# A change to a kernel

A Trainium2 kernel in Tile. Each change is traced through the code before it is run; then its result is given, and at the end why.

## The inputs

From the reference program:

~~~python
kernel_name = 'mk_cond_seq_d2_seqx_r2_9f001e'
~~~

The reference program's inputs, by name, type and shape:

~~~text
x: float32 [8, 512, 512]
cond_1024: float32 [8, 512]
mask_BxSxSx11_ik0: int32 [8, 512, 512, 11]
L0_cond_W_self: float32 [512, 1024]
L0_cond_b_self: float32 [512]
L0_cond_w_bias: float32 [11]
L0_cond_b_bias: float32 []
L0_cond_Wq: float32 [2, 512, 512]
L0_cond_bq: float32 [2, 512]
L0_cond_Wk: float32 [2, 512, 512]
L0_cond_bk: float32 [2, 512]
L0_cond_Wout: float32 [2, 16, 32, 512]
L0_cond_bout: float32 [2, 512]
L1_cond_ln_g: float32 [512]
L1_cond_ln_b: float32 [512]
L1_cond_Wg: float32 [512, 512]
L1_cond_bg: float32 [512]
L1_cond_Wb: float32 [512, 512]
L1_cond_bb: float32 [512]
L1_cond_Wqkv: float32 [1536, 512]
L1_cond_bqkv: float32 [1536]
L1_cond_Wp: float32 [512, 512]
L1_cond_bp: float32 [512]
L1_cond_W1: float32 [2048, 512]
L1_cond_b1: float32 [2048]
L1_cond_W2: float32 [512, 2048]
L1_cond_b2: float32 [512]
~~~

## The kernel

This version passes the check below. Parts that the changes do not touch are left out, as marked.

~~~python
import math
from contextlib import ExitStack
import concourse.bass as bass
import concourse.tile as tile
from concourse import mybir
from concourse.masks import make_identity
from concourse._compat import with_exitstack
F32 = mybir.dt.float32
BF16 = mybir.dt.bfloat16
I32 = mybir.dt.int32
AF = mybir.ActivationFunctionType
ALU = mybir.AluOpType
AX = mybir.AxisListType
PSUM = bass.MemoryType.PSUM
DRAM = bass.MemoryType.DRAM
B, N, F = 8, 512, 512
P = 128
C = N // P
H = 16
DH = F // H
HG = H // 4
NG = 20
D2 = 2 * NG
HM = H * D2
KB = HM // P
L = 11
BH = B // 2
MH = BH * NG
BIG = 9000000000000000.0
EPS = 1e-05
COLS = ["bk0", "bk1", "bq0", "bq1", "b_self", "b_q", "b_k", "b_v"]
GATE_VECS = ["bg", "bb", "ln_g", "ln_b"]
ROW_BP, ROW_BOUT = 0, 1
@with_exitstack
def graph_then_self_attention(ctx: ExitStack, tc: tile.TileContext, x, x_t, near, near_t, labels, w_self_t, wq, wk_t,
                              wout_t, wg_t, wb_t, wqkv_t, wp_t, cols, gate_vecs, rows, out):
    nc = tc.nc
    def blocks(ap):
        return ap.rearrange("(c p) f -> p c f", p=P)
    const = ctx.enter_context(tc.tile_pool(name="const", bufs=1))
    dram = ctx.enter_context(tc.tile_pool(name="dram", bufs=1, space=DRAM))
    ident = const.tile([P, P], F32, name="ident")
    make_identity(nc, ident)
    nv = len(COLS) * C
    vec = const.tile([P, nv + C * DH + L + 1], F32, name="vec")
# ... lines 46 to 48 left out
    minus_half = const.tile([P, C], F32, name="minus_half")
    nc.vector.memset(minus_half, -0.5)
    gates_t = const.tile([P, 2, C, B], F32, name="gates_t")
    gates = dram.tile([B, 2, F], F32, name="gates")
    mid = dram.tile([B, N, F], F32, name="mid")
    q_d = dram.tile([B, HM], F32, name="q_d")
    vo_d = dram.tile([B, 2, NG, F], F32, name="vo_d")
    wring = ctx.enter_context(tc.tile_pool(name="wring", bufs=4))
    xp = ctx.enter_context(tc.tile_pool(name="xp", bufs=3))
    turned = ctx.enter_context(tc.tile_pool(name="turned", bufs=2))
    feat = ctx.enter_context(tc.tile_pool(name="feat", bufs=1))
    kv = ctx.enter_context(tc.tile_pool(name="kv", bufs=2))
    qk0 = ctx.enter_context(tc.tile_pool(name="qk0", bufs=1))
    small = ctx.enter_context(tc.tile_pool(name="small", bufs=4))
    att_scale = 1.0 / math.sqrt(F)
    W1 = []
    def weight(name, src):
        t = wring.tile([P, C, F], F32, tag="w", name=name)
        nc.sync.dma_start(t, blocks(src))
        return t
    XQ, Z, HT, Q, K, V, AO, GATE, STATS, PAIRS = {}, {}, {}, {}, {}, {}, {}, {}, {}, {}
    def statistics(src, name):
        st = small.tile([P, 6], F32, tag="st", name=f"st_{name}")
        nc.vector.bn_stats(st, src)
        mv = small.tile([P, 2], F32, tag="mv", name=f"mv_{name}")
        nc.vector.bn_aggr(mv, st)
        nc.vector.tensor_scalar(mv[:, 1:2], mv[:, 1:2], EPS, None, ALU.add)
        nc.gpsimd.tensor_tensor(mv[:, 1:2], mv[:, 1:2], minus_half[:, 0:1], ALU.pow)
        STATS[name] = mv
    def fetch(b):
        XQ[b] = xp.tile([P, C, F], F32, tag="x", name=f"xq_{b}")
        nc.sync.dma_start(XQ[b], blocks(mid[b]))
    def norm_stats(b, c, src=None):
        statistics((src or XQ[b])[:, c, :], f"{b}_{c}")
    def norm(b, c, src=None):
        if c == 0:
            Z[b] = turned.tile([P, C, F], F32, tag="turned", name=f"z_{b}")
        mv = STATS[f"{b}_{c}"]
        nc.vector.tensor_scalar(Z[b][:, c, :], (src or XQ[b])[:, c, :], mv[:, 0:1], mv[:, 1:2], ALU.subtract, ALU.mult)
    def bias(b, c):
        nc.gpsimd.tensor_tensor(XQ[b][:, c, :], XQ[b][:, c, :], bp_bc, ALU.add)
    def turn(b, f):
        if f == 0:
            pool = turned if b == 1 else feat
            HT[b] = pool.tile([P, C, N], F32, tag="turned" if b == 1 else "feat", name=f"ht_{b}")
        pz = bank(f"pz_{b}_{f}")
        for c in range(C):
            nc.tensor.transpose(pz[:, c * P:(c + 1) * P], Z[b][:, c, f * P:(f + 1) * P], ident)
        factor, term = (gates_t[:, i, f, b:b + 1] for i in range(2))
        nc.scalar.activation(HT[b][:, f, :], pz, AF.Identity, bias=term, scale=factor)
    class Group:
        def __init__(self, name, stationary, moving, after):
            self.name, self.stationary, self.moving, self.after = name, stationary, moving, after
        def half(self, n):
            if n == 0:
                self.out = bank(self.name)
            for k in (2 * n, 2 * n + 1):
                nc.tensor.matmul(self.out, self.stationary(k), self.moving(k), start=(k == 0), stop=(k == C - 1))
            if n == 1:
                self.after(self.out)
    def q_or_k(i, f):
        def after(out):
            if f == 0:
                dst = qk0.tile([P, N], F32, tag="qk"[i], name=f"{'qk'[i]}_0_0")
            else:
                if f < 3:
                    PAIRS[i, 0, f // 2] = qkp.tile([P, 2, N], F32, tag="qk"[i], name=f"{'qk'[i]}_0_pair_{f // 2}")
# ... lines 116 to 119 left out
            else:
                nc.vector.tensor_scalar(dst, out, b_col, None, ALU.add)
            (Q, K)[i][0, f] = dst
        return Group(f"pqk_0_{i}_{f}", lambda k: W1[i][:, k, f * P:(f + 1) * P], lambda k: HT[0][:, k, :], after)
    def value(c):
        def after(out):
            if c == 0:
                V[0] = kv.tile([P, C, HM], F32, tag="kv", name="v_0")[:, :, 0:F]
            nc.scalar.copy(V[0][:, c, :], out)
        return Group(f"pv1_0_{c}", lambda k: HT[0][:, k, c * P:(c + 1) * P], lambda k: W1[2][:, k, :], after)
    M = F // 2
    def quarter(t, p, q):
        return t[:, 2 * p:2 * p + 2, M * q:M * (q + 1)]
    with ExitStack() as l0:
        w0 = l0.enter_context(tc.tile_pool(name="w0", bufs=1))
        two = l0.enter_context(tc.tile_pool(name="two", bufs=2))
        three = l0.enter_context(tc.tile_pool(name="three", bufs=3))
        pro = l0.enter_context(tc.tile_pool(name="pro", bufs=1))
        feat01 = l0.enter_context(tc.tile_pool(name="feat01", bufs=1))
        ps = l0.enter_context(tc.tile_pool(name="ps0", bufs=4, space=PSUM))
        ps_p = l0.enter_context(tc.tile_pool(name="ps_p", bufs=2, space=PSUM))
        l0.enter_context(tc.manual_schedule())
        def bank(name):
            return ps.tile([P, 512], F32, tag="bank", name=name)
        def pair(name):
            return ps_p.tile([P, 2, 512], F32, tag="pair", name=name)
        vtk = three.tile([P, C, 2 * MH], F32, tag="t", name="vtk")
        ws = w0.tile([P, C, F], F32, name="ws")
# ... lines 148 to 151 left out
        zeros = two.tile([P, N], F32, tag="live", name="zeros")[:, 0:2 * P]
# ... lines 153 to 156 left out
        WO = [xp.tile([P, C, F], F32, tag="x", name="wo_0"), feat.tile([P, C, F], F32, tag="feat", name="wo_1")]
        X = {}
        def load_x(b):
            X[b] = xp.tile([P, C, F], F32, tag="x", name=f"x_{b}")
            nc.sync.dma_start(X[b], blocks(x[b]))
        VT, LIVE, SF, QR = {}, {}, {}, {}
        def load_vt(b):
            VT[b] = turned.tile([P, C, N], F32, tag="turned", name=f"vt_{b}")
            for cut in (slice(0, 2), slice(2, C)) if b == 0 else (slice(0, C),):
                nc.sync.dma_start(VT[b][:, cut], blocks(x_t[b])[:, cut])
        load_vt(0)
        wc = weight("wc", w_self_t[F:2 * F, :])
        x_kv = wring.tile([MH, 2, F], F32, tag="w", name="x_kv")
        nc.sync.dma_start(x_kv, near.rearrange("i m f -> m i f"))
        load_x(0)
        def room(name):
            return w0.tile([P, 3 * C * HM], F32, tag="kq3", name=name)
        WK = {}
        for d in range(2):
            WK[d] = weight(f"wk{d}", wk_t[d])
        gate_vec = pro.tile([P, len(GATE_VECS), P], F32, name="gate_vec")
        head = pro.tile([P, 4], F32, name="head")
# ... lines 179 to 181 left out
        MASK, ADD, LABELS = {}, {}, {}
        nothing = pro.tile([P, 1], F32, name="nothing")
        nc.vector.memset(nothing, 0.0)
        def load_labels(b, halves=(0, 1)):
            for i in halves:
                LABELS[b, i] = two.tile([P, 2, D2 * L], I32, tag="labels", name=f"labels_{b}_{i}")
                nc.sync.dma_start(LABELS[b, i], labels[b, i * N // 2:(i + 1) * N // 2, :].rearrange("(c p) m -> p c m", p=P))
        def edges(b, c, halves=(0, 1)):
            if c == 0 and 0 in halves:
                MASK[b] = two.tile([P, C, D2], F32, tag="mask", name=f"mask_{b}")
                ADD[b] = two.tile([P, C, D2], F32, tag="add", name=f"add_{b}")
            src = LABELS[b, c // 2][:, c % 2, :].rearrange("p (m l) -> p m l", l=L)
            weighted = src.bitcast(F32)
            total = two.tile([P, D2], F32, tag="total", name=f"total_{b}_{c}_{halves[0]}")
            if 0 in halves:
                nc.vector.tensor_reduce(total, src, AX.X, ALU.add)
                nc.vector.tensor_tensor(MASK[b][:, c, :], total, nothing.to_broadcast([P, D2]), ALU.is_gt)
            if 1 not in halves:
                return
            nc.vector.tensor_tensor(weighted, src, edge_bc[:, None, 0:L].to_broadcast([P, D2, L]), ALU.mult)
            nc.vector.tensor_reduce(total, weighted, AX.X, ALU.add)
            nc.vector.tensor_tensor(ADD[b][:, c, :], total, edge_bc[:, L:L + 1].to_broadcast([P, D2]), ALU.add)
        def far_away(b):
            far = two.tile([P, C, D2], F32, tag="far", bufs=1, name=f"far_{b}")
            nc.vector.tensor_scalar(far, MASK[b], 1.0, BIG, ALU.subtract, ALU.mult)
            nc.vector.tensor_tensor(ADD[b], ADD[b], far, ALU.add)
        vo = w0.tile([P, 2, KB, P], F32, name="vo")
        nc.gpsimd.memset(vo, 0.0)
        def by_cond(out, w):
            for k in range(C):
                for j in range(4):
                    nc.tensor.matmul(out[DH * j:DH * (j + 1), :], cond_sb[:, k, :], w[:, k, j * P:(j + 1) * P],
                                     start=(k == 0), stop=(k == C - 1))
        def to_columns(src):
            return src.rearrange("p (j r) -> p j r", j=4)[:, :, 0:B]
        LT = {}
        def live_sums(b):
            sums = two.tile([P, C], F32, tag="sums", name=f"sums_{b}")
            for c in range(C):
                nc.scalar.activation(X[b][:, c, :], X[b][:, c, :], AF.Copy, accum_out=sums[:, c:c + 1])
            LT[b] = two.tile([P, C], F32, tag="lt", name=f"lt_{b}")
            nc.vector.tensor_scalar(LT[b], sums, 0.0, None, ALU.not_equal)
        def live_of(b):
            pl = bank(f"pl_{b}") if b else pair("pl_0")[:, 0, :]
            for c in range(C):
                nc.tensor.transpose(pl[:, c * P:(c + 1) * P], LT[b][:, c:c + 1].to_broadcast([P, P]), ident)
            LIVE[b] = two.tile([P, N], F32, tag="live", name=f"live_{b}")
            nc.scalar.copy(LIVE[b], pl)
        def self_feat_main(b, blocks_of_f):
            if 0 in blocks_of_f:
                pool, tag = (feat, "feat") if b % 3 == 2 else (feat01, f"feat{b % 3}")
                SF[b] = pool.tile([P, C, N], F32, tag=tag, name=f"sf_{b}")
            psf = {f: bank(f"psf_{b}_{f}") for f in blocks_of_f}
            for k in range(C):
                for f in blocks_of_f:
                    nc.tensor.matmul(psf[f], ws[:, k, f * P:(f + 1) * P], VT[b][:, k, :], start=(k == 0), stop=(k == C - 1))
            return psf
        def self_feat_rest(b, psf):
            for f in psf:
                o = SF[b][:, f, :]
                nc.scalar.activation(o, LIVE[b], AF.Identity, bias=col["b_self"][:, f:f + 1], scale=cond_c[:, f, b:b + 1])
                nc.vector.tensor_tensor(o, psf[f], o, ALU.add)
        def self_feat(b, blocks_of_f):
            self_feat_rest(b, self_feat_main(b, blocks_of_f))
        parts = l0.enter_context(tc.tile_pool(name="parts", bufs=1))
        SA, TB, Y0, TO_ADD0 = {}, {}, {}, []
        def a0(p, q):
            return quarter(ws, q, p)
        def weight_sums0(n):
            SA[n] = a0(1, 0) if n == 2 else parts.tile([P, 2, M], F32, name=f"s{n + 1}_self")
            x0, x1, how = ((a0(1, 0), a0(1, 1), ALU.add), (SA.get(0), a0(0, 0), ALU.subtract),
                           (a0(0, 0), a0(1, 0), ALU.subtract), (a0(0, 1), SA.get(1), ALU.subtract))[n]
            nc.vector.tensor_tensor(SA[n], x0, x1, how)
        def turned_sums(b, n):
            B11, B12, B21, B22 = (quarter(VT[b], p, q) for p in range(2) for q in range(2))
            TB[n] = {0: B12, 3: B21}.get(n) or parts.tile([P, 2, M], F32, tag=f"t{n}", name=f"ts{n + 1}_{b}")
            x0, x1 = ((B12, B11), (B22, TB.get(0)), (B22, B12), (B21, TB.get(1)))[n]
            nc.gpsimd.tensor_tensor(TB[n], x0, x1, ALU.subtract)
        def self_feat_product(b, n):
            if n == 1:
                pool, tag = (feat, "feat") if b % 3 == 2 else (feat01, f"feat{b % 3}")
                SF[b] = pool.tile([P, C, N], F32, tag=tag, name=f"sf_{b}")
            a = {1: lambda: a0(0, 0), 2: lambda: a0(0, 1), 3: lambda: SA[3], 4: lambda: a0(1, 1), 5: lambda: SA[0],
                 6: lambda: SA[1], 7: lambda: SA[2]}[n]()
            t = {1: lambda: quarter(VT[b], 0, 0), 2: lambda: quarter(VT[b], 1, 0), 3: lambda: quarter(VT[b], 1, 1),
                 4: lambda: TB[3], 5: lambda: TB[0], 6: lambda: TB[1], 7: lambda: TB[2]}[n]()
            o = bank(f"psf_{b}_p{n}").rearrange("p (m n) -> p m n", m=2)
            for m in range(2):
                for k in range(2):
                    nc.tensor.matmul(o[:, m, :], a[:, k, m * P:(m + 1) * P], t[:, k, :], start=(k == 0), stop=(k == 1))
            if n in (1, 6, 7):
                less = Y0.get(b)
                Y0[b] = parts.tile([P, 2, M], F32, tag="y", bufs=2, name=f"ys{n}_{b}")
                if n == 1:
                    nc.scalar.copy(Y0[b], o)
                    for f in range(C):
                        nc.scalar.activation(SF[b][:, f, :], LIVE[b], AF.Identity, bias=col["b_self"][:, f:f + 1],
                                             scale=cond_c[:, f, b:b + 1])
                else:
                    nc.vector.tensor_tensor(Y0[b], o, less, ALU.add)
                for p, q in {1: ((0, 0),), 6: ((0, 1),), 7: ((1, 0), (1, 1))}[n]:
                    TO_ADD0.append((quarter(SF[b], p, q), Y0[b]))
            for p, q in {2: ((0, 0),), 3: ((0, 1),), 4: ((1, 0),), 5: ((1, 1), (0, 1))}.get(n, ()):
                nc.vector.tensor_tensor(quarter(SF[b], p, q), o, quarter(SF[b], p, q), ALU.add)
        def q_row(b):
            QR[b] = two.tile([P, HM], F32, tag="q_row", name=f"q_row_{b}")
            nc.sync.dma_start(QR[b], q_d[b].partition_broadcast(P))
        sums_kv = pro.tile([MH, 2], F32, name="sums_kv")
        sfk = pro.tile([P, C, 2 * MH], F32, name="sfk")
        psk = [pair(f"psk_{i}") for i in range(2)]
        for k in range(C):
            for f in range(C):
                o = psk[f // 2][:, f % 2, :2 * MH]
                nc.tensor.matmul(o, ws[:, k, f * P:(f + 1) * P], vtk[:, k, :], start=(k == 0), stop=(k == C - 1))
        load_labels(0)
        BOUT = []
        for d in range(2):
            nc.sync.dma_start(WO[d], blocks(wout_t[d]))
            t = (three if d else two).tile([P, KB, P], F32, tag="t" if d else "wt", name=f"bout_{d}")
            BOUT.append(t.rearrange("p i n -> p (i n)")[:MH, :F])
            nc.sync.dma_start(BOUT[d], rows[ROW_BOUT + d].partition_broadcast(MH))
        scale = 1.0 / math.sqrt(DH)
        bks = pro.tile([P, 2, HG], F32, name="bks")
        bqh = pro.tile([P, 2, HG, 4], F32, name="bqh")
        for d in range(2):
            nc.vector.tensor_scalar(bks[:, d, :], col[f"bk{d}"], scale, None, ALU.mult)
            for g in range(HG):
                nc.vector.tensor_scalar(bqh[:, d, g, :], head, col[f"bq{d}"][:, g:g + 1], None, ALU.mult)
        first = self_feat_main(0, (0,))
        pcw = bank("pcw")
        by_cond(pcw[:, 2 * MH:2 * MH + P], wc)
        cond_r = two.tile([P, KB, P], F32, tag="wt", name="cond_r")[:, 0, :]
        nc.vector.tensor_copy(cond_r, pcw[:, 2 * MH:2 * MH + P])
        nc.vector.tensor_reduce(sums_kv, x_kv, AX.X, ALU.add)
        nc.vector.tensor_scalar(sums_kv, sums_kv, 0.0, None, ALU.not_equal)
        live_sums(0)
        WQ = {(d, 0): weight(f"wq{d}_0", wq[d]) for d in range(2)}
        nc.sync.dma_start(gate_vec, gate_vecs)
        load_x(1)
        first.update(self_feat_main(0, (1,)))
        for i in range(2):
            nc.tensor.transpose(pcw[:, i * MH:(i + 1) * MH], sums_kv[:, i:i + 1].to_broadcast([MH, P]), ident[:MH, :MH])
        nc.tensor.transpose(pcw[:, 2 * MH:2 * MH + P], cond_r, ident)
        cond_c = pro.tile([P, C, B], F32, name="cond_c")
        nc.vector.tensor_copy(cond_c, to_columns(pcw[:, 2 * MH:2 * MH + P]))
        nc.vector.tensor_tensor(sfk.rearrange("p f (b m) -> p f b m", b=B),
                                pcw[:, None, 0:2 * MH].rearrange("p o (b m) -> p o b m", b=B).to_broadcast([P, C, B, NG]),
                                cond_c.unsqueeze(3).to_broadcast([P, C, B, NG]), ALU.mult)
        for f in range(C):
            nc.vector.scalar_tensor_tensor(sfk[:, f, :], psk[f // 2][:, f % 2, :2 * MH], col["b_self"][:, f:f + 1], sfk[:, f, :],
                                           ALU.add, ALU.add)
        first.update(self_feat_main(0, (2,)))
        live_of(0)
        self_feat_rest(0, first)
        self_feat(0, (3,))
        for c in range(C):
            edges(0, c)
        far_away(0)
        load_vt(1)
        load_labels(1)
        kt = pro.tile([P, 2, HG, 2 * MH], F32, name="kt")
        made = kv.tile([P, C, HM], F32, tag="kv", name="made").rearrange("p c m -> p (c m)")
        nk = B * HG * D2
        kqb = made[:4, 0:nk]
        for d in range(2):
            for g2 in range(2):
                pk = pair(f"pk_{d}_{g2}")
                for g in (2 * g2, 2 * g2 + 1):
                    o = pk[:, g % 2, :2 * MH]
                    for k in range(C):
                        nc.tensor.matmul(o, WK[d][:, k, g * P:(g + 1) * P], sfk[:, k, :], start=(k == 0), stop=(k == C - 1))
                for g in (2 * g2, 2 * g2 + 1):
                    o = pk[:, g % 2, :2 * MH]
                    nc.scalar.activation(kt[:, d, g, :], o, AF.Identity, bias=bks[:, d, g:g + 1], scale=scale)
        for d in range(2):
            pb = pair(f"pb_{d}")
            for g in range(HG):
                nc.tensor.matmul(pb[:4, g // 2, (g % 2) * 2 * MH:(g % 2 + 1) * 2 * MH], bqh[:, d, g, :], kt[:, d, g, :],
                                 start=True, stop=True)
            for g in range(HG):
                nc.scalar.copy(kqb.rearrange("p (b g e) -> p b g e", b=B, g=HG)[:, :, g, d * NG:(d + 1) * NG],
                               pb[:4, g // 2, (g % 2) * 2 * MH:(g % 2 + 1) * 2 * MH].rearrange("p (b m) -> p b m", b=B))
        for j in range(4):
            nc.sync.dma_start(q_d.rearrange("b (g j e) -> b g j e", g=HG, j=4)[:, :, j, :].unsqueeze(0),
                              kqb[j:j + 1, :].rearrange("p (b g e) -> p b g e", b=B, g=HG))
        for b in range(2):
            q_row(b)
        KQ = {}
        def keys(half, f, d):
            if f == 0 and d == 0:
                most = room(f"kq3_{half}").rearrange("p (b f e) -> p b f e", b=3, f=C)
                last = kv.tile([P, C, HM], F32, tag="kv", name=f"kq1_{half}")
                for i in range(3):
                    KQ[BH * half + i] = most[:, i]
                KQ[BH * half + 3] = last
                KQ[half, "most"] = most
            most, last = KQ[half, "most"], KQ[BH * half + 3]
            name = f"pq_{half}_{f}_{d}"
            pq = [bank(f"{name}_{j}") for j in range(4)] if d and half else [t[:, j] for t in (pair(name), pair(f"{name}_")) for j in range(2)]
            for g in range(HG):
                for j in range(4):
                    on = slice(DH * j, DH * (j + 1))
                    nc.tensor.matmul(pq[j][:, g * MH:(g + 1) * MH], WQ[d, half][on, g, f * P:(f + 1) * P],
                                     kt[on, d, g, half * MH:(half + 1) * MH], start=True, stop=True)
            for j in range(4):
                src = pq[j][:, :HG * MH].rearrange("p (g b m) -> p g b m", g=HG, b=BH)
                copy = nc.scalar.copy if j % 2 else nc.vector.tensor_copy
                copy(most[:, :, f, :].rearrange("p b (g j e) -> p g j b e", g=HG, j=4)[:, :, j, :, d * NG:(d + 1) * NG],
                     src[:, :, 0:3, :])
                copy(last[:, f, :].rearrange("p (g j e) -> p g j e", g=HG, j=4)[:, :, j, d * NG:(d + 1) * NG],
                     src[:, :, 3, :])
        PW = {}
        def out_weights(d, half, ks):
            if 0 in ks:
                PW[d, half] = bank(f"pw_{d}_{half}")
            pw = PW[d, half]
            for k in ks:
                nc.tensor.matmul(pw[:MH, :], sfk[:, k, half * MH:(half + 1) * MH], WO[d][:, k, :], start=(k == 0), stop=(k == C - 1))
            if C - 1 not in ks:
                return
            vot = BOUT[d] if half else (three if d else two).tile([P, KB, P], F32, tag="t" if d else "wt", name=f"vot_{d}").rearrange(
                "p i n -> p (i n)")[:MH, :F]
            nc.vector.tensor_tensor(vot, pw[:MH, :], BOUT[d], ALU.add)
            for b in range(BH):
                nc.sync.dma_start(vo_d[BH * half + b, d], vot[NG * b:NG * (b + 1), :])
        def load_vo(b):
            src = vo_d[b].rearrange("d m f -> (d m) f")
            for h in range(H):
                r, end = h * D2, (h + 1) * D2
                while r < end:
                    i = r // P
                    to = min(end, (i + 1) * P)
                    at = DH * h - 96 * i
                    nc.sync.dma_start(vo[r - i * P:to - i * P, b % 2, i, at:at + DH],
                                      src[r - h * D2:to - h * D2, DH * h:DH * (h + 1)])
                    r = to
        T, WT = {}, {}
        def scores0(b, c):
            cut = slice(c * P, (c + 1) * P)
            pss = pair(f"pss_{b}_{c}")
            for i in range(2):
                on = slice(i * HM // 2, (i + 1) * HM // 2)
                o = pss[:, i, :HM // 2]
                for k in range(C):
                    nc.tensor.matmul(o, SF[b][:, k, cut], KQ[b][:, k, on], start=(k == 0), stop=(k == C - 1))
            t = three.tile([P, H, D2], F32, tag="t", name=f"t_{b}_{c}")
            nh = H // 2
            for i in range(2):
                nc.vector.tensor_tensor(t[:, i * nh:(i + 1) * nh], pss[:, i, :HM // 2].rearrange("p (h e) -> p h e", h=nh),
                                        QR[b][:, i * HM // 2:(i + 1) * HM // 2].rearrange("p (h e) -> p h e", h=nh), ALU.add)
            nc.gpsimd.tensor_tensor(t, t, MASK[b][:, c, None].to_broadcast([P, H, D2]), ALU.mult)
            T[b, c] = t
        def add_edges(b, c, engine=nc.gpsimd):
            engine.tensor_tensor(T[b, c], T[b, c], ADD[b][:, c, None].to_broadcast([P, H, D2]), ALU.add)
        def less_top(b, c):
            t = T[b, c]
            tv = t.rearrange("p h (d m) -> p (h d) m", d=2)
            top = three.tile([P, 2 * H, 1], F32, tag="top", name=f"top_{b}_{c}")
            nc.vector.tensor_reduce(top, tv, AX.X, ALU.max)
            nc.gpsimd.tensor_tensor(tv, tv, top.to_broadcast([P, 2 * H, NG]), ALU.subtract)
        def normalize0(b, c):
            nc.scalar.activation(T[b, c], T[b, c], AF.Exp)
            tv = T[b, c].rearrange("p h (d m) -> p (h d) m", d=2)
            den = three.tile([P, 2 * H, 1], F32, tag="den", name=f"den_{b}_{c}")
            nc.vector.tensor_reduce(den, tv, AX.X, ALU.add)
            nc.vector.reciprocal(den, den)
            nc.gpsimd.tensor_tensor(tv, tv, den.to_broadcast([P, 2 * H, NG]), ALU.mult)
        def turn_weights(b, c):
            flat = T[b, c].rearrange("p h e -> p (h e)")
            pt = pair(f"ptw_{b}_{c}").rearrange("p a n -> p (a n)")
            for i in range(KB):
                nc.tensor.transpose(pt[:, i * P:(i + 1) * P], flat[:, i * P:(i + 1) * P], ident)
            wt = two.tile([P, KB, P], F32, tag="wt", name=f"wt_{b}_{c}")
            nc.scalar.copy(wt, pt[:, :KB * P].rearrange("p (i n) -> p i n", i=KB))
            WT[b, c] = wt
        def result0(b, c):
            cut = slice(c * P, (c + 1) * P)
            po = bank(f"po_{b}_{c}")
            for g in range(HG):
                nc.tensor.matmul(po[:, g * P:(g + 1) * P], SF[b][:, g, cut], ident, is_transpose=True, start=(g == 0), stop=False)
            for i in range(KB):
                nc.tensor.matmul(po[:, 96 * i:96 * i + P], WT[b, c][:, i, :], vo[:, b % 2, i, :], start=False, stop=(i == KB - 1))
            nc.vector.scalar_tensor_tensor(X[b][:, c, :], po, 0.0, X[b][:, c, :], ALU.max, ALU.add)
            nc.sync.dma_start(mid[b, c * P:(c + 1) * P, :], X[b][:, c, :])
        def gate_vectors():
            pg = bank("pg")
            for i in range(2):
                by_cond(pg[:, i * P:(i + 1) * P], WG[i])
            gb = two.tile([P, KB, P], F32, tag="wt", name="gb")
            nc.vector.tensor_tensor(gb[:, 0:2, :], pg[:, 0:2 * P].rearrange("p (i n) -> p i n", i=2), gate_vec[:, 0:2, :], ALU.add)
            nc.vector.tensor_tensor(gb[:, 2:4, :], gb[:, 0:1, :].to_broadcast([P, 2, P]), gate_vec[:, 2:4, :], ALU.mult)
            nc.vector.tensor_tensor(gb[:, 3, :], gb[:, 3, :], gb[:, 1, :], ALU.add)
            return gb
        def gate_columns(gb):
            pr = bank("pr")
            for i in range(2):
                nc.tensor.transpose(pr[:, i * P:(i + 1) * P], gb[:, 2 + i, :], ident)
            for i in range(2):
                nc.scalar.copy(gates_t[:, i], to_columns(pr[:, i * P:(i + 1) * P]))
            for j in range(4):
                nc.sync.dma_start(gates[:, :, j * P:(j + 1) * P], gb[DH * j:DH * j + B, 2:4, :])
        for n in range(2 * C):
            d, f = n % 2, n // 2
            keys(0, f, d)
            half, d = divmod(f, 2)
            out_weights(d, half, (2 * (n % 2), 2 * (n % 2) + 1))
            if n == 3:
                load_vo(0)
        load_x(2)
        live_sums(1)
        slots = [(b, c) for b in range(B) for c in range(C)]
        scores0(*slots[0])
        add_edges(*slots[0])
        less_top(*slots[0])
        scores0(*slots[1])
        add_edges(*slots[1])
        normalize0(*slots[0])
        less_top(*slots[1])
        for c in (0, 1):
            edges(1, c)
        live_of(1)
        self_feat(1, (0, 1))
        load_vt(2)
        turned_sums(2, 2)
        for n, (b, c) in enumerate(slots):
            turn_weights(b, c)
            if n + 3 == len(slots):
                scores0(*slots[n + 2])
            if n + 1 < len(slots):
                normalize0(*slots[n + 1])
            if n + 3 < len(slots):
                scores0(*slots[n + 2])
            if n + 2 < len(slots):
                add_edges(*slots[n + 2], nc.vector if n + 3 == len(slots) else nc.gpsimd)
            if c == 1 and b + 2 < B:
                live_sums(b + 2)
            if n < 2:
                self_feat(1, (c + 2,))
            elif b + 1 + c // 2 < B:
                for i in ((4, 5), (3,), (1, 2), (6, 7))[c]:
                    self_feat_product(b + 1 + c // 2, i)
            if 26 <= n < len(slots) - 2:
                less_top(*slots[n + 2])
            if c == 1 and b + 3 < B:
                load_vt(b + 3)
            if n in (10, 11, 12, 13):
                keys(1, n - 10, 0)
            if n in (24, 25):
                for f in (2 * (n - 24), 2 * (n - 24) + 1):
                    turn(0, f)
            group = {26: lambda: q_or_k(0, 0), 27: lambda: q_or_k(1, 0), 29: lambda: value(0), 30: lambda: value(1),
                     31: lambda: value(2)}.get(n, lambda: None)()
            if group:
                group.half(0)
                if n < 30:
                    group.half(1)
            if n == 10:
                gate_columns(gb)
            result0(b, c)
            if c == 1 and b + 2 < B:
                live_of(b + 2)
            if n >= 30:
                group.half(1)
            if b + 1 + c // 2 < B:
                edges(b + 1 + c // 2, (c + 2) % 4, (0,))
            if 15 <= n < 19:
                norm_stats(0, n - 15, early)
            if n < 26:
                less_top(*slots[n + 2])
            if n in (10, 11, 12, 13):
                keys(1, n - 10, 1)
            if b + 1 + c // 2 < B:
                edges(b + 1 + c // 2, (c + 2) % 4, (1,))
            if c == 1:
                if b + 1 < B:
                    far_away(b + 1)
                    load_vo(b + 1)
                if b + 2 < B:
                    load_labels(b + 2, (1,))
            if c == 0 and b + 2 < B:
                load_labels(b + 2, (0,))
            if c == 2 and b + 2 < B:
                q_row(b + 2)
            if c == C - 1 and b + 3 < B:
                load_x(b + 3)
            if n == 4:
                WG = [weight("wg", wg_t), weight("wb", wb_t)]
            if n == 8:
                gb = gate_vectors()
                WQ.update({(d, 1): weight(f"wq{d}_1", wq[d]) for d in range(2)})
            if n < 2:
                for i in ((0, 1), (3, 2))[n]:
                    weight_sums0(i)
            if b + 2 + c // 3 < B:
                turned_sums(b + 2 + c // 3, (0, 1, 3, 2)[c])
            if TO_ADD0:
                sf, y = TO_ADD0.pop(0)
                nc.vector.tensor_tensor(sf, y, sf, ALU.add)
            if n in (17, 18, 19, 24):
                i = min(n - 17, 3)
                W1.append(weight(f"w1_{i}", (*(wqkv_t[i] for i in range(3)), wp_t)[i]))
            if n in (23, 28):
                fetch((n - 23) // 5)
            if n == 9:
                early = weight("early", mid[0])
            for i in {21: (0,), 22: (1,), 23: (2, 3)}.get(n, ()):
                norm(0, i, early)
    w1 = ctx.enter_context(tc.tile_pool(name="w1", bufs=1, reuse_waits="tile"))
    qkp = ctx.enter_context(tc.tile_pool(name="qkp", bufs=3, reuse_waits="tile"))
    aop = ctx.enter_context(tc.tile_pool(name="aop", bufs=3, reuse_waits="tile"))
    gp = ctx.enter_context(tc.tile_pool(name="gp", bufs=1, reuse_waits="tile"))
    op = ctx.enter_context(tc.tile_pool(name="op", bufs=2, reuse_waits="tile"))
    ep = ctx.enter_context(tc.tile_pool(name="ep", bufs=8, reuse_waits="tile"))
    tp = ctx.enter_context(tc.tile_pool(name="tp", bufs=8, reuse_waits="tile"))
    ps_g = ctx.enter_context(tc.tile_pool(name="ps_g1", bufs=3, space=PSUM))
    ps_a = ctx.enter_context(tc.tile_pool(name="ps_a1", bufs=1, space=PSUM))
    ps_s = ctx.enter_context(tc.tile_pool(name="ps_s1", bufs=2, space=PSUM))
    def bank(name):
        return ps_g.tile([P, 512], F32, tag="bank", name=name)
    wp = W1[3]
    bp_bc = w1.tile([P, F], F32, name="bp_bc")
    bv = w1.tile([P, C], F32, name="bv")
    hx = ctx.enter_context(tc.tile_pool(name="hx", bufs=1, reuse_waits="tile"))
    hp = ctx.enter_context(tc.tile_pool(name="hp", bufs=1, reuse_waits="tile"))
    SUMS = {}
    def a_(i, p, q):
        return quarter(W1[i], q, p)
    def weight_sums(i, n):
        if n == 2 and i < 3:
            SUMS[i, 2] = a_(i, 1, 0)
        else:
            SUMS[i, n] = w1.tile([P, 2, M], F32, name=f"s{n + 1}_{i}")
        x0, x1, how = ((a_(i, 1, 0), a_(i, 1, 1), ALU.add), (SUMS.get((i, 0)), a_(i, 0, 0), ALU.subtract),
                       (a_(i, 0, 0), a_(i, 1, 0), ALU.subtract), (a_(i, 0, 1), SUMS.get((i, 1)), ALU.subtract))[n]
        nc.vector.tensor_tensor(SUMS[i, n], x0, x1, how)
    def token_sums(b, n):
        SUMS["t", n] = (qk0.tile([P, N], F32, tag="qk"[n], name=f"t{n + 1}_{b}").rearrange("p (k n) -> p k n", k=2) if n < 2
                        else hx.tile([P, 2, M], F32, tag=f"t{n}", name=f"t{n + 1}_{b}"))
        x0, x1 = ((quarter(HT[b], 0, 1), quarter(HT[b], 0, 0)), (quarter(HT[b], 1, 1), SUMS.get(("t", 0))),
                  (quarter(HT[b], 1, 1), quarter(HT[b], 0, 1)), (quarter(HT[b], 1, 0), SUMS.get(("t", 1))))[n]
        nc.gpsimd.tensor_tensor(SUMS["t", n], x0, x1, ALU.subtract)
    def output_sums(b, n):
        B12 = quarter_of_outputs(b, 0, 1)
        x0 = quarter_of_outputs(b, *((0, 1), (1, 1), (1, 1), (1, 0))[n])
        x1 = (quarter_of_outputs(b, 0, 0), SUMS.get(("o", 0)), B12, SUMS.get(("o", 1)))[n]
        SUMS["o", n] = B12 if n == 2 else quarter_of_outputs(b, 1, 0) if n == 3 else hp.tile([P, 2, M], F32, tag=f"t{n}", name=f"to{n + 1}_{b}")
        nc.gpsimd.tensor_tensor(SUMS["o", n], x0, x1, ALU.subtract)
    def quarter_of_outputs(b, p, q):
        return AO["pair", b, p][:, :, M * q:M * (q + 1)]
    b_less = w1.tile([P, 2, 2], F32, name="b_less")
    def product(b, i, n):
        a = {1: lambda: a_(i, 0, 0), 2: lambda: a_(i, 0, 1), 3: lambda: SUMS[i, 3], 4: lambda: a_(i, 1, 1),
             5: lambda: SUMS[i, 0], 6: lambda: SUMS[i, 1], 7: lambda: SUMS[i, 2]}[n]()
        t = {1: lambda: quarter(HT[b], 0, 0), 2: lambda: quarter(HT[b], 1, 0), 3: lambda: quarter(HT[b], 1, 1), 4: lambda: SUMS["t", 3],
             5: lambda: SUMS["t", 0], 6: lambda: SUMS["t", 1], 7: lambda: SUMS["t", 2]}[n]()
        out = bank(f"pst_{b}_{i}_{n}").rearrange("p (m n) -> p m n", m=2)
        fixed, moving = (t, a) if i == 2 else (a, t)
        for m in range(2):
            for k in range(2):
                nc.tensor.matmul(out[:, m, :], fixed[:, k, m * P:(m + 1) * P], moving[:, k, :], start=(k == 0), stop=(k == 1))
        if i == 2 and n == 1:
            V[b] = kv.tile([P, C, HM], F32, tag="kv", name=f"v_{b}")[:, :, 0:F]
        elif n == 1:
            for f in range(C):
                if f % 2 == 0:
                    PAIRS[i, b, f // 2] = qkp.tile([P, 2, N], F32, tag="qk"[i], name=f"{'qk'[i]}_{b}_pair_{f // 2}")
                (Q, K)[i][b, f] = PAIRS[i, b, f // 2][:, f % 2, :]
        def c_(p, q):
            return V[b][:, 2 * q:2 * q + 2, M * p:M * (p + 1)] if i == 2 else PAIRS[i, b, p][:, :, M * q:M * (q + 1)]
        if n == 1 and i < 2:
            bias_2 = col["b_q" if i == 0 else "b_k"][:, 2:4].unsqueeze(2).to_broadcast([P, 2, M])
            nc.vector.tensor_tensor(c_(1, 0), out, bias_2, ALU.add)
        elif n == 1:
            nc.vector.tensor_copy(c_(1, 0), out)
        for dst, src in {2: [((0, 0), (1, 0))], 6: [((1, 0), (1, 0))], 5: [((1, 1), (1, 0))], 3: [((0, 1), (1, 1))],
                         4: [((1, 0), (1, 0))], 7: [((1, 1), (1, 1)), ((1, 0), (1, 0))]}.get(n, ()):
            if i < 2 and n in (2, 3):
                for j in range(2):
                    nc.vector.scalar_tensor_tensor(c_(*dst)[:, j, :], out[:, j, :], b_less[:, i, j:j + 1], c_(*src)[:, j, :], ALU.add, ALU.add)
            else:
                nc.vector.tensor_tensor(c_(*dst), out, c_(*src), ALU.add)
    Y, TO_ADD = {}, []
    def add_gathered():
        for residual, y in TO_ADD:
            nc.gpsimd.tensor_tensor(residual, y, residual, ALU.add)
        TO_ADD.clear()
    def output_product(b, n):
# ... lines 669 to 676 left out
        def c_(p, q):
            return XQ[b][:, 2 * q:2 * q + 2, M * p:M * (p + 1)]
        if n in (1, 6, 7):
            before = Y.get(b)
            Y[b] = hp.tile([P, 2, M], F32, tag="y", bufs=2, name=f"y{n}_{b}")
# ... lines 682 to 689 left out
    def load_gate(b):
        pool, tag, shape = (turned, "turned", [P, C, F]) if b == B - 1 else (gp, "gate", [P, 2, F])
        GATE[b] = pool.tile(shape, F32, tag=tag, name=f"gate_{b}")[:, 0:2, :]
        nc.sync.dma_start(GATE[b], gates[b].partition_broadcast(P))
    def project(b, c, n):
        if c == 0 and n == 0:
            load_gate(b)
        out = bank(f"ppj_{b}_{c}_{n}")[:, 0:M]
        on = slice(n * M, (n + 1) * M)
        for k in range(C):
            nc.tensor.matmul(out, AO[b, k][:, c * P:(c + 1) * P], wp[:, k, on], start=(k == 0), stop=(k == C - 1))
        h1 = XQ[b][:, c, :]
        nc.vector.tensor_tensor(h1[:, on], out, h1[:, on], ALU.add)
    O = {}
    def finish(b, c, part):
# ... lines 705 to 707 left out
        elif part == "norm":
            mv = STATS[f"h1_{b}_{c}"]
            o = O[b, c] = op.tile([P, F], F32, tag="o", name=f"o_{b}_{c}")
# ... lines 711 to 717 left out
    def finish_last():
        b, c = B - 1, C - 1
        h1, gate = XQ[b][:, c, :], GATE[b]
        st = small.tile([P, 2, 6], F32, tag="st2", bufs=1, name="st_last")
        mv = small.tile([P, 2], F32, tag="mv", name="mv_last")
        o, rest = (op.tile([P, F], F32, tag="o", name=name) for name in ("o_last", "rest"))
# ... lines 724 to 733 left out
        nc.vector.bn_aggr(mv, st)
        nc.vector.tensor_scalar(mv[:, 1:2], mv[:, 1:2], EPS, None, ALU.add)
        nc.gpsimd.tensor_tensor(mv[:, 1:2], mv[:, 1:2], minus_half[:, 0:1], ALU.pow)
        nc.vector.scalar_tensor_tensor(o, h1, mv[:, 0:1], gate[:, 0, :], ALU.subtract, ALU.mult)
# ... lines 738 to 743 left out
    S, E, ET, TOP, DEN, PAO = {}, {}, {}, {}, {}, {}
    def scores(n):
        b, g, c = steps[n]
        S[n] = [ps_s.tile([P, 2, N], F32, tag="s", name=f"s_{n}_{pair}") for pair in range(2)]
        for j in range(4):
            on = slice(DH * j, DH * (j + 1))
            nc.tensor.matmul(S[n][j // 2][:, j % 2, :], Q[b, g][on, c * P:(c + 1) * P], K[b, g][on, :], start=True, stop=True)
    def tops(n, pair):
        if pair == 0:
            TOP[n] = small.tile([P, 4], F32, tag="top", name=f"top_{n}")
            DEN[n] = small.tile([P, 4], F32, tag="den", name=f"den_{n}")
            E[n] = []
        nc.vector.tensor_reduce(TOP[n][:, 2 * pair:2 * pair + 2], S[n][pair], AX.X, ALU.max, negate=True)
    def exps(n, pair):
        for j in (2 * pair, 2 * pair + 1):
            e = ep.tile([P, N], F32, tag="e", name=f"e_{n}_{j}")
            nc.scalar.activation(e, S[n][pair][:, j % 2, :], AF.Exp, bias=TOP[n][:, j:j + 1], accum_out=DEN[n][:, j:j + 1])
            E[n].append(e)
    def normalize(n, pair):
        at = slice(2 * pair, 2 * pair + 2)
        nc.vector.reciprocal(DEN[n][:, at], DEN[n][:, at])
        for j in (2 * pair, 2 * pair + 1):
            engine = nc.vector if n + 1 == len(steps) and j == 3 else nc.gpsimd
            engine.tensor_scalar(E[n][j], E[n][j], DEN[n][:, j:j + 1], att_scale, ALU.mult, ALU.mult)
    def turn_probs(n, j, copy):
        pt = bank(f"pt1_{n}_{j}")
        for k in range(C):
            nc.tensor.transpose(pt[:, k * P:(k + 1) * P], E[n][j][:, k * P:(k + 1) * P], ident)
        et = ET[n, j] = tp.tile([P, C, P], F32, tag="et", name=f"et_{n}_{j}")
        copy(et, pt.rearrange("p (k n) -> p k n", k=C))
    def weigh(n):
# ... lines 775 to 778 left out
        elif c == 0 or last:
            PAO[b, g] = ps_a.tile([P, 512], F32, tag="pao", name=f"pao_{b}_{g}_{c}")
        at = slice(c * P, (c + 1) * P)
# ... lines 782 to 786 left out
    def outputs(n):
        b, g, c = steps[n]
        last = b == B - 1
        at = slice(c * P, (c + 1) * P)
        if c == (0 if last else C - 1):
            if not last:
                if g % 2 == 0:
                    AO["pair", b, g // 2] = aop.tile([P, 2, N], F32, tag="ao", name=f"ao_{b}_pair_{g // 2}")
                AO[b, g] = AO["pair", b, g // 2][:, g % 2, :]
            else:
                if g == 0:
                    AO[b] = feat.tile([P, C, N], F32, tag="feat", name=f"ao_{b}")
# ... lines 799 to 803 left out
    def made(i, *ns):
        return [("product", i, n) for n in ns]
# ... lines 806 to 810 left out
    JOBS = {0: own + made(v, 1, 2, 6, 5, 3, 7, 4) + made(q, 1, 2, 6, 5) + made(k, 1, 2, 6) + [None] + made(q, 3) + end}
    for b in range(1, B - 1):
        JOBS[b] = (late[:1] + [None] + late[1:] + [("output", 1, n) for n in (2, 3, 6, 7, 4)] + made(v, 1) + [None]
                   + made(v, 2, 6, 5, 3, 7, 4) + made(q, 1, 2, 6, 5) + made(k, 1) + [None] + made(k, 2, 6) + made(q, 3) + [None] + end)
    JOBS[B - 2][14:] = (made(q, 1, 2) + [None] + made(q, 6, 5) + made(k, 1) + [None] + made(k, 2, 6) + made(q, 3) + [None]
                        + made(k, 5, 3) + made(q, 4) + [None] + made(q, 7) + made(k, 4) + made(k, 7))
    JOBS[B - 1] = [("late", v, 4), None, ("late", v, 7)]
    for block in ((B - 2, 0), (B - 2, 1), (B - 2, 2), (B - 2, 3), (B - 1, 0), (B - 1, 1), (B - 1, 2)):
        for n in range(2):
            JOBS[B - 1] += [("project",) + block + (n,)] + [None] * (len(JOBS[B - 1]) > 3)
    FINISH = {}
    for b in range(1, B):
# ... lines 823 to 828 left out
    SUMS_AT = {3: 0, 4: 1, 5: 2, 6: 3}
    OUTPUT_SUMS_AT = {1: (1, 1), 2: (1, 2), 3: (1, 3), 10: (0, 0)}
    OWN = {}
    def finish_parts(part):
        for block in FINISH.get((b, at), ()):
            if block[2] == part:
                finish(*block)
    def job(b, slot):
        what = JOBS[b][slot] if slot < len(JOBS[b]) else None
        if what is None:
            return
        kind, *of = what
# ... lines 841 to 853 left out
    with tc.manual_schedule():
        nc.vector.tensor_scalar(bv, col["b_v"], att_scale, None, ALU.mult)
        for i, name in enumerate(("b_q", "b_k")):
            nc.vector.tensor_tensor(b_less[:, i, :], col[name][:, 0:2], col[name][:, 2:4], ALU.subtract)
# ... lines 858 to 954 left out
def kernel(**inputs):
# ... lines 956 to 959 left out
    def columns(v):
        return v.reshape(C, P).T
# ... lines 962 to 975 left out
    edge = np.tile(np.concatenate([a["L0_cond_w_bias"], a["L0_cond_b_bias"].reshape(1)]), (P, 1))
    arrays = {
# ... lines 978 to 991 left out
        "gate_vecs": gate_vecs.reshape(P, len(GATE_VECS), P),
        "rows": np.concatenate([a["L1_cond_bp"][None], a["L0_cond_bout"]], axis=0),
    }
    nc = bacc.Bacc("TRN2", target_bir_lowering=False, num_devices=1, dynamic_dma_scratch_size=1024)
    given, args = {}, []
    for name, v in arrays.items():
        v = np.ascontiguousarray(v)
        given[f"in_{name}"] = v
        args.append(nc.dram_tensor(f"in_{name}", v.shape, mybir.dt.from_np(v.dtype), kind="ExternalInput").ap())
    args.append(nc.dram_tensor("out", (B, N, F), F32, kind="ExternalOutput").ap())
# ... lines 1002 to 1006 left out
~~~

## The check

Each version is built for the chip and then run in the instruction-level simulator with its race detector on. The run must end, and the outputs must be finite and agree with the reference within bounds. A version can fail by a data race, a semaphore race, a deadlock, NaN or inf, wrong values, a read of memory that it has not written, or a refusal by the build. The simulator fills memory that was never written with NaN and refuses most reads of bytes that still belong to an earlier tile. Tile gives a tile its slot at its first write; tiles of one tag take their slots in the order in which the code first writes them, while other ready work may be reordered; a deadlock over slots is found when the kernel is built. The race detector takes semaphore waits and drains, with what follows from them, as order. Queue order serves between TensorE's matmuls and transposes, except in the row-tile case below; on another engine it does not order a compute instruction's write after an earlier compute instruction's read, whatever the distance. It also counts as data races, when nothing orders them, two engines on one PSUM bank and 32-partition quadrant, reads included; two matmuls from different row tiles of one tiling mode into one bank and quadrant; and two Pool instructions in which different Q7 cores both read or both write the same 16 partitions, the cores being counted from each operand's start partition. A wait on an engine's compute instruction covers its earlier compute instructions. Most reads of SBUF or PSUM bytes last written under another tensor's name are refused, padding included.

## Change 1, to the kernel above

~~~diff
--- before.py
+++ after.py
@@ -283,6 +283,10 @@
                     TO_ADD0.append((quarter(SF[b], p, q), Y0[b]))
             for p, q in {2: ((0, 0),), 3: ((0, 1),), 4: ((1, 0),), 5: ((1, 1), (0, 1))}.get(n, ()):
                 nc.vector.tensor_tensor(quarter(SF[b], p, q), o, quarter(SF[b], p, q), ALU.add)
+        def add_gathered0(some=None):
+            for sf, y in TO_ADD0[:some]:
+                nc.vector.tensor_tensor(sf, y, sf, ALU.add)
+            del TO_ADD0[:some]
         def q_row(b):
             QR[b] = two.tile([P, HM], F32, tag="q_row", name=f"q_row_{b}")
             nc.sync.dma_start(QR[b], q_d[b].partition_broadcast(P))
@@ -339,6 +343,10 @@
         far_away(0)
         load_vt(1)
         load_labels(1)
+        for i in (0, 1, 3, 2):
+            weight_sums0(i)
+        for i in (2, 0, 1):
+            turned_sums(1, i)
         kt = pro.tile([P, 2, HG, 2 * MH], F32, name="kt")
         made = kv.tile([P, C, HM], F32, tag="kv", name="made").rearrange("p c m -> p (c m)")
         nk = B * HG * D2
@@ -500,9 +508,11 @@
         for c in (0, 1):
             edges(1, c)
         live_of(1)
-        self_feat(1, (0, 1))
+        for i in (1, 2, 6, 7):
+            self_feat_product(1, i)
+        turned_sums(1, 3)
         load_vt(2)
-        turned_sums(2, 2)
+        add_gathered0()
         for n, (b, c) in enumerate(slots):
             turn_weights(b, c)
             if n + 3 == len(slots):
@@ -516,7 +526,8 @@
             if c == 1 and b + 2 < B:
                 live_sums(b + 2)
             if n < 2:
-                self_feat(1, (c + 2,))
+                for i in ((5, 3), (4,))[n]:
+                    self_feat_product(1, i)
             elif b + 1 + c // 2 < B:
                 for i in ((4, 5), (3,), (1, 2), (6, 7))[c]:
                     self_feat_product(b + 1 + c // 2, i)
@@ -569,14 +580,11 @@
             if n == 8:
                 gb = gate_vectors()
                 WQ.update({(d, 1): weight(f"wq{d}_1", wq[d]) for d in range(2)})
-            if n < 2:
-                for i in ((0, 1), (3, 2))[n]:
-                    weight_sums0(i)
+            if n == 0:
+                turned_sums(2, 2)
             if b + 2 + c // 3 < B:
                 turned_sums(b + 2 + c // 3, (0, 1, 3, 2)[c])
-            if TO_ADD0:
-                sf, y = TO_ADD0.pop(0)
-                nc.vector.tensor_tensor(sf, y, sf, ALU.add)
+            add_gathered0(1)
             if n in (17, 18, 19, 24):
                 i = min(n - 17, 3)
                 W1.append(weight(f"w1_{i}", (*(wqkv_t[i] for i in range(3)), wp_t)[i]))
~~~

### Trace

1. The diff, in order.
 - New `add_gathered0(some)`: issues the additions queued in `TO_ADD0` (all, or the first `some`) on VectorE and deletes them.
 - After `load_labels(1)`: `weight_sums0` in order 0, 1, 3, 2 (ws and the `s1`, `s2`, `s4` tiles of `parts`), then `turned_sums(1, ...)` for 2, 0, 1 (quarters of vt_1, tags `t2` and `t1`).
 - Before the loop: `self_feat(1, (0, 1))` becomes products 1, 2, 6, 7 of b=1 (PSUM tag `bank`, SBUF tags `feat1` and `y`), then `turned_sums(1, 3)`, `load_vt(2)`, `add_gathered0()`. `turned_sums(2, 2)` leaves this place.
 - Trips 0 and 1: products 5, 3 and then 4 of b=1 replace `self_feat(1, (c + 2,))`.
 - End of trip: `weight_sums0` is gone, `turned_sums(2, 2)` comes at n=0, and `add_gathered0(1)` replaces the pop.

2. Does destroying part of `ws` early hurt a reader? `weight_sums0(2)` writes `SA[2] = a0(1, 0)` in place. Full-`ws` readers are the `psk` matmuls and `self_feat_main(0, ...)`, all before `far_away(0)`. The former b=1 readers are the removed `self_feat` calls. Order 0, 1, 3, 2 gives s1 = a10 + a11, s2 = s1 - a00, s4 = a01 - s2, then a00 - a10 over a10. Only the last overwrites an input, after its other use. Products read a00, a01, a11 and `SA[0..3]`, never plain a10. The sums are right.

3. Are the b=1 turned sums taken from intact quarters? n=2 reads B22 - B12 before n=0 overwrites B12 with B12 - B11; n=1 then reads B22 - `TB[0]`. `TB[3]` overwrites B21 with B21 - `TB[1]`, and product 2, the only reader of plain B21, is issued before it. Product 3 reads B22, never overwritten. This matches the order used for b≥2. The operands are float32 SBUF on GpSimd, legal.

4. Does the `TB` dictionary get rebound before a b=1 product reads it? Product 7 takes `TB[2]` and product 6 `TB[1]` before the loop. Product 5 takes `TB[0]` in trip 0, before that trip's `turned_sums(2, 2)` and `turned_sums(2, 0)`. Product 4 takes `TB[3]` in trip 1; `TB[3]` is rebound at the end of trip 2. Tags `t1` and `t2` have one slot each, and their old readers precede the new first writes. No mismatch.

5. Slots of `turned` (bufs=2): vt_0, vt_1, vt_2, vt_3. `load_vt(2)` follows the last use of vt_0. `load_vt(3)` stands in trip 1 after product 4, the last reader of vt_1. These reuses follow code order.

6. PSUM: products 1, 2, 6, 7 take one `bank` tile each out of four. p1 is read by `nc.scalar.copy(Y0[b], o)`, the others by VectorE additions. The banks by themselves ask for no more than the pool has.

7. The `y` tag: `Y0[b] = parts.tile([P, 2, M], F32, tag="y", bufs=2, ...)`. How many of these tiles are live at once in the new sequence? By hand for b=1:
 - Product 1: ys1_1 gets a slot by the ScalarE copy. `TO_ADD0` = [(SF 00, ys1)].
 - Product 2: adds its PSUM tile to SF 00. No `y` tile.
 - Product 6: ys6_1 gets the second slot by `tensor_tensor(Y0[b], o, less, ALU.add)`, reading ys1. `TO_ADD0` = [(00, ys1), (01, ys6)].
 - Product 7: ys7_1 is first written by the same kind of VectorE instruction, reading ys6. It needs a third slot, or one given back.
 - Only after that, and after `turned_sums(1, 3)` and `load_vt(2)`, does `add_gathered0()` issue the four additions, the first of which reads ys1 and the second ys6.

8. Can either slot be free when ys7_1 wants it? A tile's release depends on all its accessors. For ys1 these are the copy, the addition of product 6 and the first gathered addition. For ys6 they are its write, the addition of product 7 itself and the second gathered addition. ys6 cannot be freed for an instruction that reads it. ys1 stays occupied until a VectorE instruction that the code places behind the ys7_1 write. Taking slots from a free pool rather than a ring does not help, since both are occupied.

9. Could the gathered addition of ys1 be issued ahead? Its inputs do not depend on ys7_1, so a scheduler free to move VectorE work could do it. This region is under `l0.enter_context(tc.manual_schedule())`, whose name and use point to the code's order being kept. VectorE's queue is strict FIFO, as the Trainium skill says on its PSUM page, so an instruction waiting at its head blocks the addition that would free it. The wait is then circular: ys7_1 write waits for ys1's release, that for the first gathered addition, and that for its turn behind the ys7_1 write.

10. How did the earlier cadence avoid this? Take b=2 before the change. Trip 2 issues products 1 and 2 and pops one entry at its end: the addition of ys1. Trip 3 issues product 6 and then 7; ys7 takes the slot of ys1, whose readers (the popped addition and product 6) are both already issued. Trip 3's end pops ys6's entry, trips 4 and 5 pop ys7's two. Before the next b at trip 6 the list is empty. So the loop has at most two live `y` tiles, exactly bufs=2. The new prologue drops the pop between product 2 and product 7, and reaches three.

11. Remaining places. `add_gathered0(1)` slices and deletes one entry, or none on an empty list, so trips from 2 on keep the old cadence. The SF quarters for b=1 would be right: 00 = p1 + p2, 01 = ys6 + p5 + p3, 10 = ys7 + p4, 11 = ys7 + p5, complete by the end of trip 1, while `scores0` for b=1 first runs in trip 2. `LIVE[1]` is made by `live_of(1)` and `cond_c` long before product 1. `feat1` is first used here.

12. Weighing. Values, operands and the other slots come out sound. The fault is step 7: three live `y` tiles on two slots, with the freeing VectorE addition queued behind the instruction that needs the slot. It does not depend on timing, and the build's slot check should meet it before any simulation. The only doubt is whether the builder may pull the ys1 addition forward despite the manual schedule. The forecast is a deadlock over the `y` slots at build time.

Verdict before the run: it deadlocks (chance of passing: 8 in 100).

### Result

The version deadlocked.

~~~text
DeadlockException: Deadlock detected!
Tile ys7_1_773 (needed by I-774, InstTensorTensor from kernel.py::281) is waiting for a slot of tag 'y' of pool 'parts' (bufs=2); all of that tag's slots are held by ys1_1_749, ys6_1_766.
If the tiles on a line above must be live at the same time, raise bufs= for their tag or give some of them another tag.
  line 1010, in kernel: with tile.TileContext(nc) as tc:
~~~

## Trying a fix

Steps 7 to 9 found it: ys7_1 wants a slot of tag 'y' (bufs=2) while ys1_1 and ys6_1 hold both, and the addition that frees ys1_1 stands behind product 7. A repair must issue that addition before product 7; directly after product 2 restores step 10's cadence.

~~~diff
--- before.py
+++ after.py
@@ -511,4 +511,6 @@
         for i in (1, 2, 6, 7):
             self_feat_product(1, i)
+            if i == 2:
+                add_gathered0(1)
         turned_sums(1, 3)
         load_vt(2)
~~~

With the ys1_1 addition after product 2, its last reader is product 6, issued before ys7_1 is first written, so two slots suffice. The later `add_gathered0()` issues the other three, and trip 0 starts with an empty list. No tile or bank is added. The remaining risk is a second fault that the build's stop concealed, for instance over vt_1 or `ws`, whose recounted orders look sound. Chance of passing: 88 in 100.

The patched version passed the check.

The run confirms that two `y` slots suffice once `add_gathered0(1)` stands between products 2 and 6, and no second fault appeared; the patched version was not run on a chip. The patch cures the fault and keeps every line of the change. It gives up only the gathering of all four prologue additions behind `load_vt(2)`: the first joins VectorE's queue earlier. No other printed place needs mending. The word "must" before the run was too strict: the message also names a larger `bufs=` or another tag for the `y` tiles, neither of which was run.

## Why change 1 failed

The deciding rule is Tile's release rule: a slot returns only after all accessors of its tile, so a deferred reader holds it even when the value has long been computed. Under `tc.manual_schedule()` that reader is not moved ahead of the write that wants the slot. Before the change the lines were protected by the pop at the end of each trip, between products 2 and 6.

On a chip. The build stops while the instructions are being ordered, so no program exists and nothing reaches a chip.

The trace in hindsight. The forecast was right. Step 7 decided it by counting three live tiles, and step 8 showed why neither slot returns. The four additions of step 7 hold on recounting: the list has ys1 once, ys6 once and ys7 twice. Step 9 rested partly on a guess, that `manual_schedule` keeps the code's order; the deadlock settles that doubt, since the build did not pull the ys1 addition forward. The orders that the trace closed for `ws`, `TB` and `turned` are in the patched version as well, which passed.

To carry over. When instructions are regrouped under a manual schedule, list for each tag the deferred readers that the old order issued in between, and count the live tiles against `bufs` at each new first write.
